# A change to a kernel

A Trainium2 kernel in raw Bass. Each change is traced through the code before it is run; then its result is given, and at the end why.

## The inputs

From the reference program:

~~~python
kernel_name = 'mk_seq_preln_d1_jaxref_r4_537309'
_drawn_inputs = setup_inputs
def setup_inputs(seed: int=0):
    np.random.seed(seed)
    _w = jnp.asarray
    def _L0_attn_setup():
        import jax, jax.numpy as jnp
        import numpy as np
        B, T, E, H = (2, 512, 256, 16)
        D = E // H
        key = jax.random.key(seed)
        k = jax.random.split(key, 6)
        return {'x': jax.random.normal(k[0], (B, T, E), dtype=jnp.float32), 'w_att_val': jax.random.normal(k[1], (H, D, D), dtype=jnp.float32) * (6.0 / D) ** 0.5, 'wv_w': jax.random.normal(k[2], (E, E), dtype=jnp.float32) * E ** (-0.5), 'wv_b': jnp.zeros((E,), dtype=jnp.float32), 'out_w': jax.random.normal(k[3], (E, E), dtype=jnp.float32) * E ** (-0.5), 'out_b': jnp.zeros((E,), dtype=jnp.float32)}
    _L0_attn_in = _L0_attn_setup()
    def _L0_ffn_setup():
        import jax, jax.numpy as jnp
        import numpy as np
        BLOCK = 16
        _GRID = jnp.array([0.0, 0.5, 1.0, 1.5, 2.0, 3.0, 4.0, 6.0], dtype=jnp.float32)
        _MID = jnp.array([0.25, 0.75, 1.25, 1.75, 2.5, 3.5, 5.0], dtype=jnp.float32)
        def fp4_quant_dequant(x):
            shape = x.shape
            xb = x.reshape(shape[:-1] + (shape[-1] // BLOCK, BLOCK))
            scale = jnp.max(jnp.abs(xb), axis=-1, keepdims=True) / 6.0
            scale = jnp.maximum(scale, jnp.float32(1e-12))
            xn = xb / scale
            idx = jnp.searchsorted(_MID, jnp.abs(xn))
            q = _GRID[idx] * jnp.sign(xn) * scale
            return q.reshape(shape)
        def fp4_linear(x, w):
            xq = fp4_quant_dequant(x)
            wq = fp4_quant_dequant(w)
            return jnp.einsum('bsk,nk->bsn', xq, wq)
        key = jax.random.key(seed)
        k1, k2, k3, k4 = jax.random.split(key, 4)
        H, I = (256, 704)
        x = jax.random.normal(k1, (4, 1024, H), dtype=jnp.float32)
        w_gate = jax.random.normal(k2, (I, H), dtype=jnp.float32) * 0.02
        w_up = jax.random.normal(k3, (I, H), dtype=jnp.float32) * 0.02
        w_down = jax.random.normal(k4, (H, I), dtype=jnp.float32) * 0.02
        return {'x': x, 'w_gate': w_gate, 'w_up': w_up, 'w_down': w_down}
    _L0_ffn_in = _L0_ffn_setup()
    _d = {'L0_attn_x': _L0_attn_in['x'], 'L0_attn_w_att_val': _L0_attn_in['w_att_val'], 'L0_attn_wv_w': _L0_attn_in['wv_w'], 'L0_attn_wv_b': _L0_attn_in['wv_b'], 'L0_attn_out_w': _L0_attn_in['out_w'], 'L0_attn_out_b': _L0_attn_in['out_b'], 'L0_ffn_w_gate': _L0_ffn_in['w_gate'], 'L0_ffn_w_up': _L0_ffn_in['w_up'], 'L0_ffn_w_down': _L0_ffn_in['w_down']}
    _x0 = _d['L0_attn_x']
    _d['L0_attn_x'] = jax.random.normal(jax.random.fold_in(jax.random.key(seed), 1), (16, 512, 256), dtype=_x0.dtype)
    del _x0
    return _d
def setup_inputs(seed=0):
    import zlib
    import numpy as np
    out = dict(_drawn_inputs(seed))
    spreads = {'L0_attn_wv_b': (0.0, 0.1), 'L0_attn_out_b': (0.0, 0.1)}
    factors = {}
    for name, (base, spread) in spreads.items():
        noise = np.random.default_rng([zlib.crc32(name.encode()), seed]).standard_normal(out[name].shape)
        drawn = base * np.exp(spread * noise) if base else spread * noise
        out[name] = jnp.asarray(drawn.astype(out[name].dtype))
    for name, factor in factors.items():
        out[name] = (out[name] * factor).astype(out[name].dtype)
    return out
~~~

## The kernel

This version passes the check below. Parts that the changes do not touch are left out, as marked.

~~~python
import concourse.bass as bass
from concourse import mybir
from contextlib import ExitStack
F32 = mybir.dt.float32
F32R = mybir.dt.float32r
U32 = mybir.dt.uint32
I32 = mybir.dt.int32
ALU = mybir.AluOpType
ACT = mybir.ActivationFunctionType
AX = mybir.AxisListType
P = 128
B, T, E = 16, 512, 256
H, D = 16, 16
I = 704
TT = T // P
TILES = B * TT
HALVES = E // P
HH = H // HALVES
QUAD = 4
QUADS = H // QUAD
BLK = 16
VW = 32
KM = 96
KS = KM + 2
# ... lines 25 to 37 left out
def fp4_quantize(dve, src, out, work, magnitude, scale, inverse, step, done):
    f = blocks(src)
    if not (isinstance(done, int) and done == 0):
        dve.wait_ge(step, done)
    dve.tensor_reduce(scale, f, AX.X, ALU.max, apply_absolute_value=True).then_inc(step, 1)
# ... lines 43 to 63 left out
def wait(eng, semaphore, count):
    if not (isinstance(count, int) and count <= 0):
        eng.wait_ge(semaphore, count)
def rounds(eng, body, first, loop, last):
    for n in range(first, 2 * loop[0]):
# ... lines 69 to 74 left out
def build(nc, x, w_att, wv_w, wv_b, out_w, out_b, w_gate, w_up, w_down, out):
    def dram(name, shape, dt):
        return nc.dram_tensor(name, shape, dt, kind="Internal").ap()
    x_split = dram("x_split", [B, HALVES, 2, D, HH, T], F32)
    q_split = dram("q_split", [B, HALVES, 2, D, HH, T], F32)
    values = dram("values", [B, TT, P, E], F32)
    max_rows = dram("max_rows", [B * QUADS, 2 * QUAD * TT, TT, 32], F32)
    whole = ExitStack()
    with whole:
        def sb(name, shape, dt=F32, ctx=whole):
            return ctx.enter_context(nc.sbuf_tensor(name, shape, dt))
        x_all = sb("x_all", [P, TILES, E])
        ident = sb("ident", [P, P])
        gate_up_T = sb("gate_up_T", [P, HALVES, 2 * I])
        down_T = sb("down_T", [P, len(FK), E])
        out_T = sb("out_T", [P, HALVES, E])
        out_bias = sb("out_bias", [P, E])
        minus_half = sb("minus_half", [P, TT])
        eps = sb("eps", [P, TT])
        with ExitStack() as prep:
            tiles = dict(
                qw_high=sb("qw_high", [P, HALVES, P], F32R, prep),
                qw_low=sb("qw_low", [P, HALVES, P], F32R, prep),
                vw_high=sb("vw_high", [P, HALVES, E], F32R, prep),
                vw_low=sb("vw_low", [P, HALVES, E], F32R, prep),
                v_bias=sb("v_bias", [P, E], F32, prep),
            )
            with ExitStack() as ctx:
                weights_block(nc, ctx, x, w_att, wv_w, wv_b, out_w, out_b, w_gate, w_up, w_down,
                              x_all, ident, minus_half, eps, gate_up_T, down_T, out_T, out_bias, **tiles)
            with ExitStack() as ctx:
                prepare_block(nc, ctx, x_all, ident, minus_half, eps, x_split, q_split, values, **tiles)
        with ExitStack() as ctx:
            attention_block(nc, ctx, x_all, ident, out_T, out_bias, x_split, q_split, values, max_rows)
        with ExitStack() as ctx:
            ffn_block(nc, ctx, x_all, ident, minus_half, eps, gate_up_T, down_T, out)
def weights_block(nc, ctx, x, w_att, wv_w, wv_b, out_w, out_b, w_gate, w_up, w_down,
                  x_all, ident, minus_half, eps, gate_up_T, down_T, out_T, out_bias,
                  qw_high, qw_low, vw_high, vw_low, v_bias):
    def sb(name, shape, dt=F32):
        return ctx.enter_context(nc.sbuf_tensor(name, shape, dt))
    def sem(name):
        return ctx.enter_context(nc.semaphore(name))
    NGU = 2 * I // P
    SPLIT, REST = I // P, I % P
    gu = sb("gu", [P, NGU, E])
    gu_work = sb("gu_work", [P, NGU, E])
    gu_mag = sb("gu_mag", [P, NGU, E])
    dn = sb("dn", [P, HALVES, I])
    vw = sb("vw", [P, HALVES, E])
    ow = sb("ow", [P, HALVES, E])
    vw_dh = sb("vw_dh", [P, HALVES, E])
    vw_T = sb("vw_T", [P, HALVES, E])
    qw = sb("qw", [P, HALVES, P])
    scale = sb("scale", [P, NGU * E // BLK])
    inverse = sb("inverse", [P, NGU * E // BLK])
    bank = [ctx.enter_context(nc.psum_tensor(f"turn{k}", [P, 512], F32)) for k in range(8)]
# ... lines 132 to 141 left out
    for n in range(HALVES):
        for a in range(HALVES):
            turns.append((ow[:, n, a * P:(a + 1) * P], out_T[:, a, n * P:(n + 1) * P], 0, (ow_loaded, 16)))
# ... lines 145 to 148 left out
    for n in range(HALVES):
        for k, (at, width) in enumerate(FK):
            turns.append((dn[:, n, at:at + width], down_T[0:width, k, n * P:(n + 1) * P], 2 * FP4_STEPS, None))
    with nc.Block() as block:
        @block.sync
        def _(sp):
# ... lines 155 to 165 left out
            for n in range(4):
                part = B // 4
# ... lines 168 to 186 left out
        def _(act):
# ... lines 188 to 191 left out
            for n, (src, dst, _, _) in enumerate(turns):
                act.wait_ge(turned, n + 1)
                rows = dst.shape[0]
                act.activation(dst, bank[n % 8][0:rows, 0:P], ACT.Copy).then_inc(moved, 1)
        @block.tensor
        def _(pe):
            pe.wait_ge(ident_made, 1)
            for n, (src, dst, steps, other) in enumerate(turns):
                if other is not None:
                    pe.wait_ge(*other)
# ... lines 202 to 206 left out
                pe.transpose(bank[n % 8][0:rows, 0:P], src, ident[:, :]).then_inc(turned, 1)
# ... lines 208 to 235 left out
def prepare_block(nc, ctx, x_all, ident, minus_half, eps, x_split, q_split, values,
                  qw_high, qw_low, vw_high, vw_low, v_bias):
    def sb(name, shape, dt=F32):
        return ctx.enter_context(nc.sbuf_tensor(name, shape, dt))
    def sem(name):
        return ctx.enter_context(nc.semaphore(name))
# ... lines 242 to 246 left out
    xn = pair("xn", [P, TT, E])
    xh, xl = pair("xh", [P, HALVES, T], F32R), pair("xl", [P, HALVES, T], F32R)
    qh, ql = pair("qh", [P, HALVES, T], F32R), pair("ql", [P, HALVES, T], F32R)
    v = pair("v", [P, TT, E])
    turn_bank = [[ctx.enter_context(nc.psum_tensor(f"xt{u}{a}", [P, T], F32)) for a in range(HALVES)]
                 for u in range(2)]
    q_bank = [ctx.enter_context(nc.psum_tensor(f"qb{a}", [P, T], F32)) for a in range(HALVES)]
    v_bank = [ctx.enter_context(nc.psum_tensor(f"vb{a}", [P, E], F32)) for a in range(2)]
# ... lines 255 to 262 left out
    ROUNDS = (-3, (1, B // 2 - 2), B)
    def exists(n):
        return not isinstance(n, int) or 0 <= n < B
    def stored(n, u, per_batch):
        return (n - u) * (per_batch * 8) + per_batch * 16
    with nc.Block() as block:
# ... lines 269 to 282 left out
        def _(dve):
            def low_x(n, u):
                wait(dve, x_stored[u], stored(n - 2, u, 2) if not isinstance(n, int) or n >= 2 else 0)
# ... lines 286 to 302 left out
            def low_q(n, u):
                wait(dve, q_stored[u], stored(n - 2, u, 2) if not isinstance(n, int) or n >= 2 else 0)
# ... lines 305 to 309 left out
            def take_values(n, u):
                wait(dve, v_stored[u], stored(n - 2, u, 1) if not isinstance(n, int) or n >= 2 else 0)
# ... lines 312 to 336 left out
        def _(act):
            def body(n, u):
                if exists(n + 1):
                    wait(act, x_stored[1 - u], stored(n - 1, 1 - u, 2) if not isinstance(n, int) or n >= 1 else 0)
                    for a in range(HALVES):
                        act.wait_ge(x_turned, HALVES * (n + 1) + a + 1)
                        act.activation(xh[1 - u][:, a, :], turn_bank[1 - u][a][:, :], ACT.Copy).then_inc(xh_done, 1)
                if exists(n):
                    wait(act, q_stored[u], stored(n - 2, u, 2) if not isinstance(n, int) or n >= 2 else 0)
                    for a in range(HALVES):
                        act.wait_ge(q_made, HALVES * n + a + 1)
                        act.activation(qh[u][:, a, :], q_bank[a][:, :], ACT.Copy, scale=D ** -0.5)\
                           .then_inc(qh_done, 1)
            rounds(act, body, *ROUNDS)
        @block.tensor
        def _(pe):
            def turn(n, u):
                wait(pe, xl_done, HALVES * (n - 1))
                for a in range(HALVES):
                    for s in range(TT):
                        if a == 0:
                            pe.wait_ge(xn_done, TT * n + s + 1)
                        t = pe.transpose(turn_bank[u][a][:, s * P:(s + 1) * P],
                                         xn[u][:, s, a * P:(a + 1) * P], ident[:, :])
                    t.then_inc(x_turned, 1)
            def products(n, u):
                for a in range(HALVES):
                    pe.wait_ge(xl_done, HALVES * n + a + 1)
                    wait(pe, ql_done, HALVES * (n - 1) + a + 1)
                    terms = [(qw_low, xl), (qw_low, xh), (qw_high, xl), (qw_high, xh)]
                    for k, (w, xs) in enumerate(terms):
                        m = pe.matmul(q_bank[a][:, :], w[:, a, :], xs[u][:, a, :],
                                      start=(k == 0), stop=(k == len(terms) - 1))
                    m.then_inc(q_made, 1)
                for s in range(TT):
                    wait(pe, v_done, TT * n + s - 1)
                    terms = [(xs, w, a) for xs, w in ((xl, vw_low), (xl, vw_high), (xh, vw_low), (xh, vw_high))
                             for a in range(HALVES)]
                    for k, (xs, w, a) in enumerate(terms):
                        m = pe.matmul(v_bank[s % 2][:, :], xs[u][:, a, s * P:(s + 1) * P], w[:, a, :],
                                      start=(k == 0), stop=(k == len(terms) - 1))
                    m.then_inc(v_made, 1)
            def body(n, u):
                if exists(n + 1):
                    turn(n + 1, 1 - u)
                if exists(n):
                    products(n, u)
            rounds(pe, body, *ROUNDS)
        @block.sync
        def _(sp):
            def rows(t, n, hl):
                return t[bass.ds(n, 1), :, hl].rearrange("o a d h t -> (d h) (o a) t")
            def body(n, u):
                if exists(n + 1):
                    m, w = n + 1, 1 - u
                    sp.wait_ge(xl_done, HALVES * m + HALVES)
                    sp.dma_start(rows(x_split, m, 0), xh[w][:, :, :].bitcast(F32)).then_inc(x_stored[w], 16)
                    sp.dma_start(rows(x_split, m, 1), xl[w][:, :, :].bitcast(F32)).then_inc(x_stored[w], 16)
                if exists(n):
                    sp.wait_ge(ql_done, HALVES * n + HALVES)
                    sp.dma_start(rows(q_split, n, 0), qh[u][:, :, :].bitcast(F32)).then_inc(q_stored[u], 16)
                    sp.dma_start(rows(q_split, n, 1), ql[u][:, :, :].bitcast(F32)).then_inc(q_stored[u], 16)
                    sp.wait_ge(v_done, TT * n + TT)
                    sp.dma_start(values[bass.ds(n, 1)].rearrange("o s p c -> p (o s) c"), v[u][:, :, :])\
                      .then_inc(v_stored[u], 16)
            rounds(sp, body, *ROUNDS)
            for u in range(2):
                sp.wait_ge(x_stored[u], 32 * (B // 2))
                sp.wait_ge(q_stored[u], 32 * (B // 2))
                sp.wait_ge(v_stored[u], 16 * (B // 2))
def attention_block(nc, ctx, x_all, ident, out_T, out_bias, x_split, q_split, values, max_rows):
    def sb(name, shape, dt=F32):
        return ctx.enter_context(nc.sbuf_tensor(name, shape, dt))
    def pb(name, shape):
        return ctx.enter_context(nc.psum_tensor(name, shape, F32))
    def sem(name):
        return ctx.enter_context(nc.semaphore(name))
    q_stack = [sb(f"q_stack{g}", [P, QUAD, T], F32R) for g in range(QUADS)]
    x_stack = [sb(f"x_stack{g}", [P, QUAD, T], F32R) for g in range(QUADS)]
    v_dense = [sb(f"v_dense{g}", [P, TT, QUAD * D]) for g in range(QUADS)]
    v = [sb(f"v_quad{g}", [P, TT, QUAD, VW]) for g in range(QUADS)]
    probs = [sb(f"probs{j}", [P, QUAD, T]) for j in range(TT)]
    pv_rows = [sb(f"pv_rows{u}", [P, T]) for u in range(2)]
    o_rows = sb("o_rows", [P, TT, E])
    o_T = [sb(f"o_T{a}", [P, T]) for a in range(HALVES)]
    neg_max = [sb(f"neg_max{u}", [P, QUAD * TT]) for u in range(2)]
# ... lines 423 to 430 stand in the diff
    max_loaded = [sem(f"max_loaded{g}") for g in range(QUADS)]
    v_loaded = [sem(f"v_loaded{g}") for g in range(QUADS)]
    STACK = 6 * 16
    zeros_set, ones_set, v_spread = sem("zeros_set"), sem("ones_set"), sem("v_spread")
    bias_added, max_stored = sem("bias_added"), sem("max_stored")
    m_ready, m_used, m_split, m_low, m_turned = (
        sem(n) for n in ("m_ready", "m_used", "m_split", "m_low", "m_turned"))
    s_ready, p_ready, pv_done, pv_saved = (
# ... lines 439 to 444 stand in the diff
        if isinstance(b, int) and b == B:
            order = ("rows3", "turn0", "turn1", "proj0", "proj1")
        else:
# ... lines 448 to 454 stand in the diff
        @block.gpsimd
        def _(pool):
            for g in range(QUADS):
                pool.memset(x_stack[g][96:KS, :, :].bitcast(F32), 1.0).then_inc(ones_set, 1)
            pool.wait_ge(ones_set, QUADS)
            for g in range(QUADS):
                pool.memset(v[g][:, :, :, D:VW], 0.0).then_inc(ones_set, 1)
            pool.wait_ge(ones_set, 2 * QUADS)
            for g in range(QUADS):
                pool.memset(v[g][:, :, :, D:D + 1], 1.0).then_inc(ones_set, 1)
            pool.wait_ge(ones_set, 3 * QUADS)
            def quad(b, g, first):
                i = QUADS * b + g
                pool.wait_ge(v_loaded[g], 16 * (b + 1))
                if not first:
                    pool.wait_ge(pv_done, TT * (i - QUADS) + TT)
                at = x_all[:, bass.ds(i, 1), :].rearrange("p o e -> p (o e)")
                pool.tensor_tensor(at, at, out_bias[:, :], ALU.add).then_inc(bias_added, 1)
                pool.tensor_copy(v[g][:, :, :, 0:D], v_dense[g][:, :, :].rearrange("p s (h d) -> p s h d", d=D))\
                    .then_inc(v_spread, 1)
            for g in range(QUADS):
                quad(0, g, True)
            with pool.Fori(1, B) as b:
                for g in range(QUADS):
                    quad(b, g, False)
        @block.sync
        def _(sp):
            def load_stacks(b, g):
                a, h0 = g * QUAD // HH, g * QUAD % HH
                for k in range(4):
                    src = q_split[bass.ds(b, 1), a, k // 2, :, h0:h0 + QUAD, :]
                    sp.dma_start(q_stack[g][D * k:D * k + D, :, :].bitcast(F32), src.rearrange("o d h t -> (o d) h t"))\
                      .then_inc(stack_loaded[g], 16)
                for k in range(2):
                    src = x_split[bass.ds(b, 1), a, :, :, h0:h0 + QUAD, :]
                    sp.dma_start(x_stack[g][2 * D * k:2 * D * k + 2 * D, :, :].bitcast(F32),
                                 src.rearrange("o l d h t -> (o l d) h t")).then_inc(stack_loaded[g], 16)
            def load_values(b, g):
                src = values[bass.ds(b, 1), :, :, g * QUAD * D:(g + 1) * QUAD * D]
                sp.dma_start(v_dense[g][:, :, :], src.rearrange("o s p c -> p (o s) c")).then_inc(v_loaded[g], 16)
            def load_maxima(i, b, g):
                sp.wait_ge(m_turned, i + 1)
                for r in range(TT):
                    sp.dma_start(max_rows[bass.ds(i, 1), :, r, :].rearrange("o c t -> (o c) t"),
                                 max_turned[g % 2][32 * r:32 * r + 32, :]).then_inc(max_stored, 16)
                sp.wait_ge(max_stored, 16 * TT * (i + 1))
                sp.dma_start(q_stack[g][96:KS, :, :].bitcast(F32),
                             max_rows[bass.ds(i, 1)].rearrange("o (l h s) r t -> (o l) h (s r t)", l=2, h=QUAD))\
                  .then_inc(max_loaded[g], 16)
            def quad(b, g, last):
                i = QUADS * b + g
                if not last:
                    sp.wait_ge(s_ready, QUAD * TT * (i + 1))
                    load_stacks(b + 1, g)
                if not (last and g >= 2):
                    load_maxima(i + 2, b + (g + 2) // QUADS, (g + 2) % QUADS)
                if not last:
                    sp.wait_ge(v_spread, i + 1)
                    load_values(b + 1, g)
            for g in range(QUADS):
                load_stacks(0, g)
                load_values(0, g)
            load_maxima(0, 0, 0)
            load_maxima(1, 0, 1)
            with sp.Fori(0, B - 1) as b:
                for g in range(QUADS):
                    quad(b, g, False)
            for g in range(QUADS):
                quad(B - 1, g, True)
        @block.tensor
        def _(pe):
            def max_scores(i, b, g, h, tiles, start):
# ... lines 527 to 541 stand in the diff
                if j == 0:
                    pe.wait_ge(v_spread, i + 1)
                    if not start:
                        pe.wait_ge(pv_saved, i)
                for h in range(QUAD):
# ... lines 547 to 574 stand in the diff
                ahead = not (last and g >= 2)
# ... lines 576 to 586 stand in the diff
                    if j > 0:
                        weigh_values(i, b, g, j - 1, start)
                    elif not start:
                        weigh_values(i - 1, b - (g == 0), (g - 1) % QUADS, TT - 1, False)
            for g in range(2):
                pe.wait_ge(zeros_set, 2 * g + 2)
                for h in range(QUAD):
                    max_scores(g, 0, g, h, range(TT), g == 0)
            pe.wait_ge(zeros_set, 2 * QUADS)
            pe.wait_ge(ones_set, 3 * QUADS)
            for g in range(QUADS):
                quad(0, g, True, False)
            with pe.Fori(1, B - 1) as b:
                for g in range(QUADS):
                    quad(b, g, False, False)
            for g in range(QUADS):
# ... lines 603 to 617 stand in the diff
            def turn(kind, b):
                act.wait_ge(misc_ready, use(kind, b) + 1)
                act.activation(o_T[int(kind[4])][:, :], misc[:, :], ACT.Copy).then_inc(misc_used, 1)
# ... lines 621 to 631 stand in the diff
                quad(0, g, True)
            with act.Fori(1, B) as b:
                for g in range(QUADS):
                    quad(b, g, False)
            save(LAST, QUADS - 1, False)
            turn("turn0", B)
            turn("turn1", B)
        @block.vector
# ... lines 640 to 646 stand in the diff
                if part == 0:
                    dve.wait_ge(m_used, n * (i + 1))
                    if not start:
                        dve.wait_ge(m_turned, i - 1)
                    dve.tensor_copy(max_cols[u][:, 0:n].bitcast(F32R), neg_max[u][:, :]).then_inc(m_split, 1)
                elif part == 1:
                    dve.wait_ge(m_split, i + 1)
                    dve.tensor_tensor(max_cols[u][:, n:2 * n].bitcast(F32R), neg_max[u][:, :],
                                      max_cols[u][:, 0:n], ALU.subtract).then_inc(m_low, 1)
                else:
                    dve.wait_ge(m_low, i + 1)
                    if not start:
                        dve.wait_ge(max_stored, 16 * TT * (i - 1))
                    dve.transpose(max_turned[u][:, :], max_cols[u][:, :]).then_inc(m_turned, 1)
            def other(part, kind, b):
                k = use(kind, b)
                if kind[:4] == "rows":
                    g = int(kind[4])
                    rows = misc[:, :].rearrange("p (s h c) -> p s h c", h=QUAD, c=VW)
                    if part == 0:
                        dve.wait_ge(misc_ready, k + 1)
                        dve.reciprocal(recip[:, :, :], rows[:, :, :, D]).then_inc(recip_done, 1)
                    else:
                        dve.wait_ge(recip_done, QUADS * (b - (g == 3)) + g + 1)
                        dst = o_rows[:, :, g * QUAD * D:(g + 1) * QUAD * D]\
                            .rearrange("p s (h d) -> p s h d", d=D)
                        dve.tensor_tensor(dst, rows[:, :, :, 0:D],
                                          recip[:, :, :].unsqueeze(3).broadcast_to([P, TT, QUAD, D]),
                                          ALU.mult).then_inc(misc_used, 1)
                elif part == 0:
                    dve.wait_ge(misc_ready, k + 1)
                    dve.wait_ge(bias_added, TT * b)
                    at = x_all[:, bass.ds(TT * (b - 1) + 2 * int(kind[4]), 2), :]
                    dve.tensor_tensor(at, misc[:, :].rearrange("p (s e) -> p s e", e=E), at, ALU.add)\
                       .then_inc(misc_used, 1)
            def quad(b, g, first, last):
                i = QUADS * b + g
                ahead = not (last and g >= 2)
                turning = not (last and g == 3)
                for j in range(TT):
                    kind = IN_STEP.get((g, j))
                    for s in range(TT):
                        if ahead:
                            reduce_max(i + 2, g, j, s)
                        if j == 0 and s < 3 and turning:
                            max_part(s, i + 1, (g + 1) % QUADS, first and g == 0)
                        if s < 2 and stands(kind, first) and kind[:4] != "turn":
                            other(s, kind, b)
            for g in range(QUADS):
                for t in (q_stack[g], x_stack[g]):
                    dve.memset(t[64:96, :, :].bitcast(F32), 0.0).then_inc(zeros_set, 1)
            for g in range(2):
                for h in range(QUAD):
                    for s in range(TT):
                        reduce_max(g, g, h, s)
                if g == 0:
                    for part in range(3):
                        max_part(part, g, g, True)
            for g in range(QUADS):
                quad(0, g, True, False)
            with dve.Fori(1, B - 1) as b:
                for g in range(QUADS):
                    quad(b, g, False, False)
            for g in range(QUADS):
                quad(B - 1, g, False, True)
            for kind in ("rows3", "proj0", "proj1"):
                for part in range(2):
                    other(part, kind, B)
def ffn_block(nc, ctx, x_all, ident, minus_half, eps, gate_up_T, down_T, out):
    def sb(name, shape, dt=F32):
        return ctx.enter_context(nc.sbuf_tensor(name, shape, dt))
    def pb(name, shape):
        return ctx.enter_context(nc.psum_tensor(name, shape, F32))
    def sem(name):
        return ctx.enter_context(nc.semaphore(name))
    def pair(name, shape, dt=F32):
        return [sb(f"{name}{u}", shape, dt) for u in range(2)]
    stats, mean_var, rstd = pair("f_stats", [P, 6]), pair("f_mean_var", [P, 2]), pair("f_rstd", [P, 1])
    xn, xq, x_T = pair("f_xn", [P, E]), pair("f_xq", [P, E]), pair("f_x_T", [P, HALVES, P])
    x_units, x_mag, x_level = pair("x_units", [P, E]), pair("x_mag", [P, E]), pair("x_level", [P, E])
    x_scale, x_inverse = pair("x_scale", [P, E // BLK]), pair("x_inverse", [P, E // BLK])
    gate = pair("gate", [P, 2, CH])
    h, hq, h_T = pair("h", [P, I]), pair("hq", [P, I]), pair("h_T", [P, len(FK), P])
    h_units, h_mag, h_level = pair("h_units", [P, I]), pair("h_mag", [P, I]), pair("h_level", [P, I])
    h_scale, h_inverse = pair("h_scale", [P, I // BLK]), pair("h_inverse", [P, I // BLK])
    gu_bank = [pb(f"gu_bank{c}", [P, CH]) for c in range(4)]
    x_bank = pb("x_bank", [P, HALVES, P])
    h_bank = [pb(f"h_bank{k}", [P, 4, P]) for k in range(2)]
    y_bank = pb("y_bank", [P, E])
    f_bn, f_mv, f_base, f_rstd, f_xn = (sem(n) for n in ("f_bn", "f_mv", "f_base", "f_rstd", "f_xn"))
    x_step, x_mag_done, x_quantized = sem("x_step"), sem("x_mag_done"), sem("x_quantized")
    h_step, h_mag_done, h_quantized = sem("h_step"), sem("h_mag_done"), sem("h_quantized")
    x_turned, x_moved, gu_made, gate_done, h_made, h_turned, h_moved, y_made, y_added = (
        sem(n) for n in ("f_x_turned", "f_x_moved", "gu_made", "gate_done", "h_made", "h_turned",
                         "h_moved", "y_made", "y_added"))
    stored = sem("y_stored")
    S = 6
    ROUNDS = (-4, (1, TILES // 2 - 2), TILES + 2)
    def exists(n):
        return not isinstance(n, int) or 0 <= n < TILES
    with nc.Block() as block:
        @block.gpsimd
        def _(pool):
            def deviation(n, u):
                pool.wait_ge(f_mv, n + 1)
                wait(pool, f_xn, n - 1)
                pool.tensor_tensor(rstd[u][:, :], mean_var[u][:, 1:2], eps[:, 0:1], ALU.add)\
                    .then_inc(f_base, 1)
                pool.wait_ge(f_base, n + 1)
                pool.tensor_tensor(rstd[u][:, :], rstd[u][:, :], minus_half[:, 0:1], ALU.pow)\
                    .then_inc(f_rstd, 1)
            def scale_back(n, level, scale, out, step, freed, freed_by, done):
                pool.wait_ge(step, S * (n + 1))
                wait(pool, freed, freed_by)
                pool.tensor_tensor(blocks(out), blocks(level), spread(scale, BLK), ALU.mult).then_inc(done, 1)
            def body(n, u):
                if exists(n):
                    scale_back(n, h_level[u][:, :], h_scale[u][:, :], hq[u][:, :], h_step,
                               h_turned, 2 * (n - 1), h_quantized)
                if exists(n + 3):
                    scale_back(n + 3, x_level[1 - u][:, :], x_scale[1 - u][:, :], xq[1 - u][:, :], x_step,
                               x_turned, n + 2, x_quantized)
                if exists(n + 4):
                    deviation(n + 4, u)
            rounds(pool, body, *ROUNDS)
        @block.vector
        def _(dve):
# ... lines 774 to 796 left out
            def body(n, u):
# ... lines 798 to 835 left out
                if exists(n - 2):
                    dve.wait_ge(y_made, n - 1)
                    at = x_all[:, bass.ds(n - 2, 1), :].rearrange("p o e -> p (o e)")
                    dve.tensor_tensor(at, y_bank[:, :], at, ALU.add).then_inc(y_added, 1)
# ... lines 840 to 888 left out
        def _(pe):
# ... lines 890 to 906 left out
            def turn_h(n, u):
                pe.wait_ge(h_quantized, n + 1)
                for k in range(2):
                    wait(pe, h_moved, MOVES * (n - 1) + (1 if k == 0 else MOVES))
                    for s, (at, width) in enumerate(FK[4 * k:4 * k + 4]):
                        m = pe.transpose(h_bank[k][0:width, s, :], hq[u][:, at:at + width], ident[:, :])
                    m.then_inc(h_turned, 1)
            def down(n, u):
                wait(pe, y_added, n)
                for k, (at, width) in enumerate(FK):
# ... lines 917 to 941 left out
def kernel(**inputs):
# ... lines 943 to 948 left out
    for name in _INS:
        a = _np.ascontiguousarray(inputs[name])
        arrays[f"in_{name}_dram"] = a
        args.append(nc.dram_tensor(f"in_{name}_dram", a.shape, _mybir.dt.from_np(a.dtype), kind="ExternalInput").ap())
    for i, (shape, dtype) in enumerate(_OUTS):
        dt = _mybir.dt.from_np(_np.dtype(dtype))
        args.append(nc.dram_tensor(f"out_{i}_dram", shape, dt, kind="ExternalOutput").ap())
# ... lines 956 to 959 left out
~~~

## The check

Each version is built for the chip and then run in the instruction-level simulator with its race detector on. The run must end, and the outputs must be finite and agree with the reference within bounds. A version can fail by a data race, a semaphore race, a deadlock, NaN or inf, wrong values, a read of memory that it has not written, or a refusal by the build. The simulator fills memory that was never written with NaN and refuses most reads of bytes that still belong to an earlier tile.

## Change 1, to the kernel above

~~~diff
--- before.py
+++ after.py
@@ -423,8 +423,8 @@
     max_cols = [sb(f"max_cols{u}", [P, 2 * QUAD * TT]) for u in range(2)]
     max_turned = [sb(f"max_turned{u}", [P, 2 * QUAD * TT]) for u in range(2)]
     recip = sb("recip", [P, TT, QUAD])
-    scores = [pb(f"scores{u}", [P, T]) for u in range(2)]
-    max_bank = [pb(f"max_bank{s}", [P, T]) for s in range(TT)]
+    scores = [pb(f"scores{k}", [P, T]) for k in range(3)]
+    max_bank = [pb(f"max_bank{k}", [P, T]) for k in range(3)]
     pv = pb("pv", [P, T])
     misc = pb("misc", [P, T])
     stack_loaded = [sem(f"stack_loaded{g}") for g in range(QUADS)]
@@ -439,6 +439,12 @@
         sem(n) for n in ("s_ready", "p_ready", "pv_done", "pv_saved"))
     misc_ready, misc_used, recip_done = sem("misc_ready"), sem("misc_used"), sem("recip_done")
     LAST = B * QUADS - 1
+    PRODUCTS = QUADS * QUAD * TT
+    BANK = [0, 1, 2] * (PRODUCTS // 3 - 1) + [0, 1, 2, 1]
+    assert len(BANK) == PRODUCTS
+    def bank_of(g, k):
+        at = QUAD * TT * g + k
+        return BANK[at], next(d for d in range(1, PRODUCTS) if BANK[(at - d) % PRODUCTS] == BANK[at])
     def use(kind, b):
         if isinstance(b, int) and b == 0:
             return {"rows0": 0, "rows1": 1, "rows2": 2}[kind]
@@ -448,7 +454,7 @@
             order = ("rows3", "turn0", "turn1", "proj0", "rows0", "proj1", "rows1", "rows2")
         return 8 * b - 5 + order.index(kind)
     IN_STEP = {(0, 2): "rows3", (0, 3): "turn0", (1, 0): "turn1", (1, 1): "proj0",
-               (1, 2): "rows0", (1, 3): "proj1", (2, 2): "rows1", (3, 2): "rows2"}
+               (1, 2): "rows0", (2, 0): "proj1", (2, 2): "rows1", (3, 2): "rows2"}
     def stands(kind, first):
         return kind is not None and not (first and kind in ("rows3", "turn0", "turn1", "proj0", "proj1"))
     with nc.Block() as block:
@@ -527,15 +533,16 @@
                 if h == 0 and tiles[0] == 0:
                     pe.wait_ge(stack_loaded[g], STACK * (b + 1))
                 for s in tiles:
-                    k = QUAD * TT * i + TT * h + s
-                    if not (start and h == 0):
-                        pe.wait_ge(m_used, k - TT + 1)
-                    pe.matmul(max_bank[s][:, :], q_stack[g][0:KM, h, s * P:(s + 1) * P],
+                    bank, back = bank_of(g, TT * h + s)
+                    if not (start and TT * h + s < 3):
+                        pe.wait_ge(m_used, QUAD * TT * i + TT * h + s - back + 1)
+                    pe.matmul(max_bank[bank][:, :], q_stack[g][0:KM, h, s * P:(s + 1) * P],
                               x_stack[g][0:KM, h, :], start=True, stop=True).then_inc(m_ready, 1)
             def key_scores(i, g, j, h, start):
-                if not (start and j == 0 and h < 2):
-                    pe.wait_ge(p_ready, QUAD * (TT * i + j) + h - 1)
-                pe.matmul(scores[h % 2][:, :], x_stack[g][0:KS, h, j * P:(j + 1) * P],
+                bank, back = bank_of(g, QUAD * j + h)
+                if not (start and j == 0 and h < 3):
+                    pe.wait_ge(p_ready, QUAD * (TT * i + j) + h - back + 1)
+                pe.matmul(scores[bank][:, :], x_stack[g][0:KS, h, j * P:(j + 1) * P],
                           q_stack[g][0:KS, h, :], start=True, stop=True).then_inc(s_ready, 1)
             def weigh_values(i, b, g, j, start):
                 pe.wait_ge(p_ready, QUAD * (TT * i + j + 1))
@@ -547,28 +554,29 @@
                     m = pe.matmul(pv[VW * h:VW * h + VW, :], v[g][:, j, h, :], probs[j][:, h, :],
                                   start=(j == 0), stop=(j == TT - 1))
                 m.then_inc(pv_done, 1)
-            def other(kind, b):
+            def other(half, kind, b):
                 k = use(kind, b)
-                if not (isinstance(k, int) and k == 0):
+                if half == 0 and not (isinstance(k, int) and k == 0):
                     pe.wait_ge(misc_used, k)
                 if kind[:4] == "rows":
                     g = int(kind[4])
-                    pe.wait_ge(pv_saved, QUADS * (b - (g == 3)) + g + 1)
-                    for s in range(TT):
+                    if half == 0:
+                        pe.wait_ge(pv_saved, QUADS * (b - (g == 3)) + g + 1)
+                    for s in range(2 * half, 2 * half + 2):
                         m = pe.transpose(misc[:, s * P:(s + 1) * P], pv_rows[g % 2][:, s * P:(s + 1) * P],
                                          ident[:, :])
                 elif kind[:4] == "turn":
                     a = int(kind[4])
-                    for s in range(TT):
+                    for s in range(2 * half, 2 * half + 2):
                         m = pe.transpose(misc[:, s * P:(s + 1) * P], o_rows[:, s, a * P:(a + 1) * P],
                                          ident[:, :])
                 else:
-                    for s in range(2):
-                        t = 2 * int(kind[4]) + s
-                        for a in range(HALVES):
-                            m = pe.matmul(misc[:, s * E:(s + 1) * E], o_T[a][:, t * P:(t + 1) * P],
-                                          out_T[:, a, :], start=(a == 0), stop=(a == HALVES - 1))
-                m.then_inc(misc_ready, 1)
+                    t = 2 * int(kind[4]) + half
+                    for a in range(HALVES):
+                        m = pe.matmul(misc[:, half * E:(half + 1) * E], o_T[a][:, t * P:(t + 1) * P],
+                                      out_T[:, a, :], start=(a == 0), stop=(a == HALVES - 1))
+                if half == 1:
+                    m.then_inc(misc_ready, 1)
             def quad(b, g, first, last):
                 i = QUADS * b + g
                 start = first and g == 0
@@ -576,11 +584,11 @@
                 ab, ag = b + (g + 2) // QUADS, (g + 2) % QUADS
                 for j in range(TT):
                     kind = IN_STEP.get((g, j))
-                    if stands(kind, first):
-                        other(kind, b)
                     if j == 0:
                         pe.wait_ge(max_loaded[g], 16 * (b + 1))
                     for h in range(QUAD):
+                        if h % 2 == 0 and stands(kind, first):
+                            other(h // 2, kind, b)
                         key_scores(i, g, j, h, start)
                         if ahead:
                             max_scores(i + 2, ab, ag, j, (h,), False)
@@ -603,15 +611,16 @@
                 quad(B - 1, g, False, True)
             weigh_values(LAST, B - 1, QUADS - 1, TT - 1, False)
             for kind in ("rows3", "turn0", "turn1", "proj0", "proj1"):
-                other(kind, B)
+                for half in range(2):
+                    other(half, kind, B)
         @block.scalar
         def _(act):
-            def exponentials(i, j, start, heads):
+            def exponentials(i, g, j, start, heads):
                 for h in heads:
                     act.wait_ge(s_ready, QUAD * (TT * i + j) + h + 1)
                     if not start and h == 0:
                         act.wait_ge(pv_done, TT * (i - 1) + j + 1)
-                    act.activation(probs[j][:, h, :], scores[h % 2][:, :], ACT.Exp).then_inc(p_ready, 1)
+                    act.activation(probs[j][:, h, :], scores[bank_of(g, QUAD * j + h)[0]][:, :], ACT.Exp).then_inc(p_ready, 1)
             def save(i, g, start):
                 act.wait_ge(pv_done, TT * i + TT)
                 act.activation(pv_rows[g % 2][:, :], pv[:, :], ACT.Copy).then_inc(pv_saved, 1)
@@ -621,11 +630,11 @@
             def quad(b, g, first):
                 i = QUADS * b + g
                 for j in range(TT):
-                    exponentials(i, j, first and g == 0, (0, 1))
+                    exponentials(i, g, j, first and g == 0, (0, 1))
                     kind = IN_STEP.get((g, j))
                     if stands(kind, first) and kind[:4] == "turn":
                         turn(kind, b)
-                    exponentials(i, j, first and g == 0, (2, 3))
+                    exponentials(i, g, j, first and g == 0, (2, 3))
                     if j == 0 and not (first and g == 0):
                         save(i - 1, (g - 1) % QUADS, first)
             for g in range(QUADS):
@@ -640,7 +649,7 @@
         def _(dve):
             def reduce_max(i, g, h, s):
                 dve.wait_ge(m_ready, QUAD * TT * i + TT * h + s + 1)
-                dve.tensor_reduce(neg_max[g % 2][:, TT * h + s:TT * h + s + 1], max_bank[s][:, :],
+                dve.tensor_reduce(neg_max[g % 2][:, TT * h + s:TT * h + s + 1], max_bank[bank_of(g, TT * h + s)[0]][:, :],
                                   AX.X, ALU.max, negate=True).then_inc(m_used, 1)
             def max_part(part, i, g, start):
                 u, n = g % 2, QUAD * TT
@@ -687,7 +696,7 @@
                     kind = IN_STEP.get((g, j))
                     for s in range(TT):
                         if ahead:
-                            reduce_max(i + 2, g, j, s)
+                            reduce_max(i + 2, (g + 2) % QUADS, j, s)
                         if j == 0 and s < 3 and turning:
                             max_part(s, i + 1, (g + 1) % QUADS, first and g == 0)
                         if s < 2 and stands(kind, first) and kind[:4] != "turn":
~~~

### Trace

1. Hunks in order.
- Allocation: `scores` goes from 2 to 3 PSUM tensors and `max_bank` from 4 to 3.
- `BANK`/`bank_of` added: a 64-entry table giving bank and distance back.
- `IN_STEP`: proj1 moves from (1, 3) to (2, 0).
- PE `max_scores`, `key_scores`: bank and the waits on m_used / p_ready come from `bank_of`.
- PE `other`: split into halves; misc_used is waited in half 0, misc_ready incremented in half 1.
- PE `quad`: the max_loaded wait now precedes `other`; halves sit before h = 0 and h = 2.
- PE tail: both halves per kind.
- ACT `exponentials`: gains g and reads the `bank_of` bank.
- DVE `reduce_max`: reads the `bank_of` bank, and `quad` passes (g + 2) % QUADS.

2. PSUM space. Each [P, 512] fp32 tensor is one 2 KiB bank. Before: 2 + 4 + 1 + 1 = 8. After: 3 + 3 + 1 + 1 = 8. This fits.

3. The table. PRODUCTS = 4·4·4 = 64; 64 // 3 - 1 = 20, so 60 entries plus [0,1,2,1] make 64 and the assert holds. Entries 60..63 are 0, 1, 2, 1. Distances: at 0 finds 60, d = 4; at 1 finds 63, d = 2; at 2 finds 62, d = 4; at 3 finds 0, d = 3; every other up to 62 gives 3; at 63 finds 61, d = 2. A product's number is 16i + k with i = 4b + g, so its residue mod 64 is 16g + k. The table depends on g only, which is a Python integer inside every Fori body, so bank indices are static.

4. Does the max wait cover the bank's previous reader? `pe.wait_ge(m_used, QUAD * TT * i + TT * h + s - back + 1)`: product N waits until product N - back has been reduced. First trip: N = 0, 1, 2 skip. N = 3 (bank 0) waits m_used >= 1. N = 16 (g = 1) is bank 1, back 3, and waits 14, so product 13 (bank 1) is done. N = 64 (b = 1, g = 0) has back 4 and waits 61, product 60 in bank 0; N = 65 has back 2 and waits 64, product 63 in bank 1. The counts agree, and m_used has DVE reductions alone as its source, in issue order.

5. Does DVE read the bank PE wrote? In the loop PE calls `max_scores(i + 2, ab, ag, j, (h,), False)` with ag = (g + 2) % 4, inner h = j and s = h. DVE calls `reduce_max(i + 2, (g + 2) % QUADS, j, s)`: the same g, same k. The prologue uses `reduce_max(g, g, h, s)` against `max_scores(g, 0, g, ...)`. neg_max[g % 2] keeps parity under +2, so max_part still finds its column. The former argument g would have picked the wrong bank; it was changed together with the table.

6. Scores. key_scores product n waits p_ready >= n - back + 1. For i = 0, j = 0, h = 3: 3 - 3 + 1 = 1, the exponential of product 0. For i = 4, j = 0, h = 1: 65 - 2 + 1 = 64. ACT waits `s_ready` n + 1 and reads `scores[bank_of(g, QUAD * j + h)[0]]`, the same g and k. Both waits name the right product, so a PE write never meets an ACT read of its bank.

7. The misc bank while it is half filled. Half 0 waits misc_used k; half 1 increments misc_ready. ACT and DVE touch misc only after misc_ready k + 1, and the Trainium skill's TensorE page says matmuls complete in program order, so the last one's increment covers half 0. For proj, half 1's start on columns E..2E clears bits over the whole bank, but half 0's accumulation has closed (both a terms issued) and data is not cleared. Both halves together cover s = 0..3 for rows and turn, and t = 2·kind + half with columns half·E for proj. Complete.

8. Sources held longer. rows reads pv_rows[g % 2] now as late as h = 2. rows0 at (1, 2) reads pv_rows[0], whose next writer is the save of g = 2, run by ACT in (3, 0) after `pe`'s pv_done for that quad, which PE issues after the transposes. rows3 at (0, 2) reads pv_rows[1]; the next save into it is at (2, 0). turn's o_rows is next written by rows0, after misc_ready of a later PE product. proj1 at (2, 0) reads o_T; the next turn0 copy waits for misc_ready of a later transpose. These orders hold through PE's in-order completion.

9. Sequence numbers. `order` puts proj1 between rows0 and rows1; the steps are rows0 (1, 2), proj1 (2, 0), rows1 (2, 2). In the first batch proj1 does not stand and rows0..2 are 0..2; b = 1 starts at 3. At B, the tail begins at 8·16 - 5 with rows3, turn0, turn1, proj0, proj1. No slot is skipped.

10. Can the half split deadlock DVE? At step j DVE reduces s = 0, then `other(0)` waits misc_ready, which PE gives just before h = 2. Before that PE must issue max s = 0 and s = 1. Those need products back 3 or 4, or back 2 for at = 1: each is in the previous step (s = 1, 2 or 3), which DVE has finished. The only other back of 2, at = 63, falls at g = 1, j = 3, s = 3 and needs s = 1, with no kind at that step now. No cycle.

11. Can ACT deadlock on turn? ACT does exponentials 0 and 1, then waits misc_ready, given before key score 2. PE's key scores 0 and 1 need products of the previous step. Key 3 needs h = 0, or h = 1 at 63, both before the turn. The next kind's half 0 waits for misc_used from ACT's turn, which needs nothing later. Also clear.

12. The new proj1 place, (2, 0). PE waits max_loaded[2] first, then half 0 waits misc_used of rows0 (DVE part 1 at (1, 2)). The max_loaded chain needs max_part for i done in quad (b, 1) by DVE and SP's load_maxima in quad (b, 0); neither depends on proj1. DVE at (2, 0) does reduce s = 0, max_part 0 (whose m_used count was met in the previous quad), then proj1, then max_part 1 and 2. PE supplies half 1 after two key scores, so it moves on. The max_loaded wait before turn1 at (1, 0) is the same case: its chain needs max_part from quad (b, 0). The residual add waits `bias_added` TT·b as before and touches tiles of batch b - 1 only.

13. Last trips. With `last` and g >= 2 there are no max products and DVE skips reductions likewise; proj1 still stands at (2, 0). The tail issues halves 0 and 1 of five kinds; ACT saves then turns 0 and 1, DVE does rows3, proj0, proj1. Body lines of weigh_values are partly left out, but its calls are after the h loop and keep their place.

14. Weighing. No fault was met. The riskiest access is the PE rewrite of a max bank at the wrap of the table (products 63, 64, 65); `m_used ... - back + 1` closes it with the distance taken from the same table. Expected: the run ends with correct values.

Verdict before the run: it passes the check (chance of passing: 92 in 100).

### Result

The version passed the check.

## Why change 1 passed

A near version failed with a data race:

~~~text
PsumBankConflict: PSUM bank conflict (core 0): DVE READ(max_bank0) and the earlier PE WRITE(max_bank0) both use PSUM bank 3, partitions 0-31, and nothing orders them: the earlier instruction is PE instruction #846 and engine DVE is only synchronized with PE instructions through #844.
Prior Instruction I-2160 :  PE Matmult wait:S[m_used]>=31 out=[dt.float32@max_bank0_set:[[512, 128], [1, 512]]] in=[dt.float32r@x_stack2_set:[[2048, 96], [1, 512]], dt.float32r@q_stack2_set+128:[[2048, 96], [1, 128]]] start_tensor_calc=True stop_tensor_calc=True tile_size=(128, 128) tile_position=(0, 0)  update:S[m_ready]++1
[cut]
~~~

From that version to this one:

~~~diff
--- before.py
+++ after.py
@@ -697,5 +697,5 @@
                     for s in range(TT):
                         if ahead:
-                            reduce_max(i + 2, g, j, s)
+                            reduce_max(i + 2, (g + 2) % QUADS, j, s)
                         if j == 0 and s < 3 and turning:
                             max_part(s, i + 1, (g + 1) % QUADS, first and g == 0)
~~~

The easiest place to break is the bank that DVE reads. The deciding rule comes from the code: reader and writer of a score must take their bank from the same table position. PE calls `max_scores(i + 2, ab, ag, j, (h,), False)` with `ag` = (g + 2) % QUADS. The line `reduce_max(i + 2, (g + 2) % QUADS, j, s)` gives DVE the same group, so both land on one `BANK` entry.

The near version passed `g`. The message's PE write uses `x_stack2` and `q_stack2+128`, so group 2, h = 0, s = 1: position 33, bank 0, back 3, wait 32 + 1 - 3 + 1 = 31, as printed. DVE synchronized through #844 is likely reducing product 32. `bank_of(0, 0)` sends it to `max_bank0`, while product 32 lies at position 32, bank 2. Its `m_ready` wait covers product 32 but not product 33, #846, which PE writes into `max_bank0`. With the right group, each m_ready wait names the write of the bank read, and each m_used wait names that bank's last reader.

The PSUM page says two engines on one bank and quadrant at once raise an error and colliding reads mostly get wrong data.

On a chip. No chip run of this version is shown, and a pass in the simulator leaves that open.

The trace in hindsight. The forecast was right. Step 5 decided it: it matched both group arguments and said the former `g` would pick the wrong bank, as the near run shows. Step 4 supplies the reuse waits.

Step 10 is false in "each is in the previous step (s = 1, 2 or 3)": at position 0 the back is 4, so product 0 needs s = 0 of the previous step. DVE has reduced that too, so its conclusion stands.

Step 13 is false in "Body lines of weigh_values are partly left out": the diff's context and the listing together print its whole body.

The pass settles, for the simulator, the deadlock questions of steps 10 to 12.

To carry over. When a fixed bank index becomes a table lookup by group, check that every writer and reader of a product passes the same group, especially where one runs two groups ahead, and that each reuse wait uses that table's distance.
